# Second-layer q/k projection split by head group and partly interleaved with attention, with reordered attention items, finer projection pieces and a later-allocated result tile

A Trainium2 kernel in Tile, reviewed for correctness before it was run.

## The reference

~~~python
import numpy as np
import jax
import jax.numpy as jnp
def _softmax(x, axis=-1):
    return jax.nn.softmax(x, axis=axis)
def _gelu(x):
    return jax.nn.gelu(x, approximate=True)
def _silu(x):
    return jax.nn.silu(x)
def _sigmoid(x):
    return jax.nn.sigmoid(x)
def _layernorm(x, axis=-1, eps=1e-5):
    m = jnp.mean(x, axis=axis, keepdims=True)
    v = jnp.var(x, axis=axis, keepdims=True)
    return (x - m) / jnp.sqrt(v + eps)
def _scatter_add(tgt, idx, src, axis=0):
    return tgt.at[idx].add(src)
def _segment_sum(src, seg, n):
    return jax.ops.segment_sum(src, seg, n)
kernel_name = 'mk_conv_seq_d2_conv_nchw256_a28961'
def setup_inputs(seed: int = 0):
    np.random.seed(seed)
    _w = jnp.asarray
    def _rec_inputs():
        import jax
        import jax.numpy as jnp
        _gk = jax.random.key(seed)
        x = -0.0002928 + 1 * jax.random.normal(jax.random.fold_in(_gk, 1), (16, 256, 32, 32), jnp.float32)
        return x
    x = _rec_inputs()
    def _L0_conv_setup():
        import jax, jax.numpy as jnp
        import numpy as np
        N_HEADS = 4
        D_K = 64
        SCALE = D_K ** (-0.5)
        key = jax.random.key(seed)
        k1, k2, k3, k4, k5 = jax.random.split(key, 5)
        B, C, H, W = (16, 256, 32, 32)
        x = jax.random.normal(k1, (B, C, H, W), dtype=jnp.float32)
        w_proj = jax.random.normal(k2, (C, N_HEADS * D_K * 3), dtype=jnp.float32) * C ** (-0.5)
        b_proj = jax.random.normal(k3, (N_HEADS * D_K * 3,), dtype=jnp.float32) * 0.02
        w_out = jax.random.normal(k4, (N_HEADS * D_K, C), dtype=jnp.float32) * (N_HEADS * D_K) ** (-0.5)
        b_out = jax.random.normal(k5, (C,), dtype=jnp.float32) * 0.02
        return {'x': x, 'w_proj': w_proj, 'b_proj': b_proj, 'w_out': w_out, 'b_out': b_out}
    _L0_conv_all = _L0_conv_setup()
    _L0_conv_in = {k: v for k, v in _L0_conv_all.items() if k in ('w_proj', 'b_proj', 'w_out', 'b_out', )}
    del _L0_conv_all
    def _L1_conv_setup():
        import jax, jax.numpy as jnp
        import numpy as np
        GROUPS = 32
        HEADS = 8
        EPS = 1e-05
        def group_norm(x, w, b):
            B, C, H, W = x.shape
            xg = x.reshape(B, GROUPS, C // GROUPS * H * W)
            mu = xg.mean(-1, keepdims=True)
            var = xg.var(-1, keepdims=True)
            xn = ((xg - mu) / jnp.sqrt(var + EPS)).reshape(B, C, H, W)
            return xn * w[None, :, None, None] + b[None, :, None, None]
        def attention(x, qkv_w, proj_w, proj_b, phys_bias):
            B, C, H, W = x.shape
            hd = C // HEADS
            scale = hd ** (-0.5)
            xs = x.reshape(B, C, H * W).transpose(0, 2, 1)
            qkv = xs @ qkv_w.T
            qkv = qkv.reshape(B, H * W, 3, HEADS, hd).transpose(2, 0, 3, 1, 4)
            q, k, v = (qkv[0], qkv[1], qkv[2])
            attn = jnp.einsum('bhnd,bhmd->bhnm', q, k) * scale + phys_bias
            attn = jax.nn.softmax(attn, axis=-1)
            out = jnp.einsum('bhnm,bhmd->bhnd', attn, v)
            out = out.transpose(0, 2, 1, 3).reshape(B, H * W, C)
            out = out @ proj_w.T + proj_b
            return out.transpose(0, 2, 1).reshape(B, C, H, W)
        key = jax.random.key(seed)
        ks = jax.random.split(key, 6)
        C, hid = (256, 1024)
        s = lambda n: 1.0 / np.sqrt(n)
        return {'x': jax.random.normal(ks[0], (2, C, 64, 64), jnp.float32), 'gn1_w': jnp.ones((C,), jnp.float32), 'gn1_b': jnp.zeros((C,), jnp.float32), 'gn2_w': jnp.ones((C,), jnp.float32), 'gn2_b': jnp.zeros((C,), jnp.float32), 'qkv_w': jax.random.normal(ks[1], (3 * C, C), jnp.float32) * s(C), 'proj_w': jax.random.normal(ks[2], (C, C), jnp.float32) * s(C), 'proj_b': jnp.zeros((C,), jnp.float32), 'phys_bias': jnp.zeros((1, HEADS, 1, 1), jnp.float32), 'mlp_w1': jax.random.normal(ks[3], (hid, C), jnp.float32) * s(C), 'mlp_b1': jnp.zeros((hid,), jnp.float32), 'mlp_w2': jax.random.normal(ks[4], (C, hid), jnp.float32) * s(hid), 'mlp_b2': jnp.zeros((C,), jnp.float32)}
    _L1_conv_all = _L1_conv_setup()
    _L1_conv_in = {k: v for k, v in _L1_conv_all.items() if k in ('gn1_w', 'gn1_b', 'gn2_w', 'gn2_b', 'qkv_w', 'proj_w', 'proj_b', 'phys_bias', 'mlp_w1', 'mlp_b1', 'mlp_w2', 'mlp_b2', )}
    del _L1_conv_all
    return {
        "x": x,
        "L0_conv_w_proj": _L0_conv_in["w_proj"],
        "L0_conv_b_proj": _L0_conv_in["b_proj"],
        "L0_conv_w_out": _L0_conv_in["w_out"],
        "L0_conv_b_out": _L0_conv_in["b_out"],
        "L1_conv_gn1_w": _L1_conv_in["gn1_w"],
        "L1_conv_gn1_b": _L1_conv_in["gn1_b"],
        "L1_conv_gn2_w": _L1_conv_in["gn2_w"],
        "L1_conv_gn2_b": _L1_conv_in["gn2_b"],
        "L1_conv_qkv_w": _L1_conv_in["qkv_w"],
        "L1_conv_proj_w": _L1_conv_in["proj_w"],
        "L1_conv_proj_b": _L1_conv_in["proj_b"],
        "L1_conv_phys_bias": _L1_conv_in["phys_bias"],
        "L1_conv_mlp_w1": _L1_conv_in["mlp_w1"],
        "L1_conv_mlp_b1": _L1_conv_in["mlp_b1"],
        "L1_conv_mlp_w2": _L1_conv_in["mlp_w2"],
        "L1_conv_mlp_b2": _L1_conv_in["mlp_b2"],
    }
def reference(x, L0_conv_w_proj, L0_conv_b_proj, L0_conv_w_out, L0_conv_b_out, L1_conv_gn1_w, L1_conv_gn1_b, L1_conv_gn2_w, L1_conv_gn2_b, L1_conv_qkv_w, L1_conv_proj_w, L1_conv_proj_b, L1_conv_phys_bias, L1_conv_mlp_w1, L1_conv_mlp_b1, L1_conv_mlp_w2, L1_conv_mlp_b2):
    import jax
    import jax.numpy as jnp
    def _L0_conv_ref(x, w_proj, b_proj, w_out, b_out):
        import jax, jax.numpy as jnp
        import numpy as np
        N_HEADS = 4
        D_K = 64
        SCALE = D_K ** (-0.5)
        B, C, H, W = x.shape
        S = H * W
        xs = x.reshape(B, C, S).transpose(0, 2, 1)
        qkv = (xs @ w_proj + b_proj).reshape(B, S, N_HEADS, 3 * D_K)
        q, k, v = jnp.split(qkv, 3, axis=-1)
        attn = jnp.einsum('bihd,bjhd->bijh', q, k) * SCALE
        attn = jax.nn.softmax(attn, axis=2)
        res = jnp.einsum('bijh,bjhd->bihd', attn, v).reshape(B, S, N_HEADS * D_K)
        res = res @ w_out + b_out + xs
        return res.transpose(0, 2, 1).reshape(B, C, H, W)
    def _L1_conv_ref(x, gn1_w, gn1_b, gn2_w, gn2_b, qkv_w, proj_w, proj_b, phys_bias, mlp_w1, mlp_b1, mlp_w2, mlp_b2):
        import jax, jax.numpy as jnp
        import numpy as np
        GROUPS = 32
        HEADS = 8
        EPS = 1e-05
        def group_norm(x, w, b):
            B, C, H, W = x.shape
            xg = x.reshape(B, GROUPS, C // GROUPS * H * W)
            mu = xg.mean(-1, keepdims=True)
            var = xg.var(-1, keepdims=True)
            xn = ((xg - mu) / jnp.sqrt(var + EPS)).reshape(B, C, H, W)
            return xn * w[None, :, None, None] + b[None, :, None, None]
        def attention(x, qkv_w, proj_w, proj_b, phys_bias):
            B, C, H, W = x.shape
            hd = C // HEADS
            scale = hd ** (-0.5)
            xs = x.reshape(B, C, H * W).transpose(0, 2, 1)
            qkv = xs @ qkv_w.T
            qkv = qkv.reshape(B, H * W, 3, HEADS, hd).transpose(2, 0, 3, 1, 4)
            q, k, v = (qkv[0], qkv[1], qkv[2])
            attn = jnp.einsum('bhnd,bhmd->bhnm', q, k) * scale + phys_bias
            attn = jax.nn.softmax(attn, axis=-1)
            out = jnp.einsum('bhnm,bhmd->bhnd', attn, v)
            out = out.transpose(0, 2, 1, 3).reshape(B, H * W, C)
            out = out @ proj_w.T + proj_b
            return out.transpose(0, 2, 1).reshape(B, C, H, W)
        x = x + attention(group_norm(x, gn1_w, gn1_b), qkv_w, proj_w, proj_b, phys_bias)
        h = group_norm(x, gn2_w, gn2_b)
        h = jnp.einsum('oc,bchw->bohw', mlp_w1, h) + mlp_b1[None, :, None, None]
        h = jax.nn.gelu(h, approximate=False)
        h = jnp.einsum('oc,bchw->bohw', mlp_w2, h) + mlp_b2[None, :, None, None]
        return x + h
    def _gn(v, G=32, eps=1e-5):
        B_, C_, H_, W_ = v.shape
        g = v.reshape(B_, G, C_ // G, H_, W_)
        m = jnp.mean(g, axis=(2, 3, 4), keepdims=True)
        s = jnp.var(g, axis=(2, 3, 4), keepdims=True)
        return ((g - m) / jnp.sqrt(s + eps)).reshape(v.shape)
    def _ln_c(v, eps=1e-6):
        m = jnp.mean(v, axis=1, keepdims=True)
        s = jnp.var(v, axis=1, keepdims=True)
        return (v - m) / jnp.sqrt(s + eps)
    def _ln_t(v, eps=1e-5):
        m = jnp.mean(v, axis=-1, keepdims=True)
        s = jnp.var(v, axis=-1, keepdims=True)
        return (v - m) / jnp.sqrt(s + eps)
    def _to_tokens(v):
        B_, C_, H_, W_ = v.shape
        return v.reshape(B_, C_, H_ * W_).transpose(0, 2, 1)
    def _from_tokens(t, like):
        B_, C_, H_, W_ = like.shape
        return t.transpose(0, 2, 1).reshape(B_, C_, H_, W_)
    x = _L0_conv_ref(x, L0_conv_w_proj, L0_conv_b_proj, L0_conv_w_out, L0_conv_b_out)
    x = _L1_conv_ref(x, L1_conv_gn1_w, L1_conv_gn1_b, L1_conv_gn2_w, L1_conv_gn2_b, L1_conv_qkv_w, L1_conv_proj_w, L1_conv_proj_b, L1_conv_phys_bias, L1_conv_mlp_w1, L1_conv_mlp_b1, L1_conv_mlp_w2, L1_conv_mlp_b2)
    return x
~~~

## The kernel before

This version passed the check below.

~~~python
from contextlib import ExitStack
import concourse.bass as bass
import concourse.tile as tile
from concourse import mybir
from concourse.masks import make_identity
from concourse._compat import with_exitstack
F32 = mybir.dt.float32
I32 = mybir.dt.int32
AF = mybir.ActivationFunctionType
ALU = mybir.AluOpType
AX = mybir.AxisListType
P = 128
GROUPS = 32
EPS = 1e-5
HEADS0, D0 = 4, 64
HEADS1, D1 = 8, 32
TB = 512
DEN_MAX = 1e25
DEN_MIN = 1e-20
class Later:
    def __init__(self):
        self.queue = []
    def after(self, steps, fn):
        self.queue.append([steps, fn])
    def tick(self):
        due = []
        for q in self.queue:
            q[0] -= 1
        due = [q for q in self.queue if q[0] <= 0]
        self.queue = [q for q in self.queue if q[0] > 0]
        for _, fn in due:
            fn()
    def flush(self):
        while self.queue:
            self.tick()
@with_exitstack
def kernel_body(
    ctx: ExitStack,
    tc: tile.TileContext,
    x: bass.AP,
    w_proj: bass.AP,
    b_proj: bass.AP,
    w_out: bass.AP,
    b_out: bass.AP,
    gn1_w: bass.AP,
    gn1_b: bass.AP,
    gn2_w: bass.AP,
    gn2_b: bass.AP,
    qkv_wT: bass.AP,
    proj_wT: bass.AP,
    proj_b: bass.AP,
    phys_bias: bass.AP,
    mlp_w1T: bass.AP,
    mlp_b1: bass.AP,
    mlp_w2T: bass.AP,
    mlp_b2: bass.AP,
    out: bass.AP,
):
    nc = tc.nc
    B, C, S = x.shape
    HID = mlp_w1T.shape[1]
    CC = C // P
    SB = S // P
    NT = S // TB
    HC = HID // P
    GSZ = C // GROUPS
    const = ctx.enter_context(tc.tile_pool(name="const", bufs=1))
    wp = const.tile([P, CC, 3, HEADS0, D0], F32, name="wp")
    for t in (1, 0, 2):
        for cc in range(CC):
            nc.scalar.dma_start(
                wp[:, cc, t],
                w_proj[cc * P : (cc + 1) * P, :].rearrange(
                    "p (h t d) -> p t h d", t=3, d=D0
                )[:, t],
            )
    bp = b_proj.rearrange("(g i t d) -> i t d g", i=2, t=3, d=D0)
    bqk = const.tile([P, 2, HEADS0 // 2], F32, name="bqk")
    for i in range(2):
        for t in range(2):
            nc.gpsimd.dma_start(bqk[i * D0 : (i + 1) * D0, t, :], bp[i, t])
    bv = const.tile([P, HEADS0, D0], F32, name="bv")
    nc.gpsimd.dma_start(
        bv,
        b_proj.rearrange("(h t d) -> t h d", t=3, d=D0)[2].partition_broadcast(P),
    )
    pb = const.tile([P, HEADS1], F32, name="pb")
    nc.gpsimd.dma_start(pb, phys_bias.partition_broadcast(P))
    def load_vec(v, n, name):
        t = const.tile([P, n], F32, name=name)
        nc.gpsimd.dma_start(t, v.rearrange("(c p) -> p c", p=P))
        return t
    bo = load_vec(b_out, CC, "bo")
    g1w = load_vec(gn1_w, CC, "g1w")
    g1b = load_vec(gn1_b, CC, "g1b")
    g2w = load_vec(gn2_w, CC, "g2w")
    g2b = load_vec(gn2_b, CC, "g2b")
    pjb = load_vec(proj_b, CC, "pjb")
    m1b = load_vec(mlp_b1, HC, "m1b")
    m2b = load_vec(mlp_b2, CC, "m2b")
    def load_mat(w, name):
        k, n = w.shape
        t = const.tile([P, k // P, n], F32, name=name)
        nc.scalar.dma_start(t, w.rearrange("(c p) n -> p c n", p=P))
        return t
    wo = load_mat(w_out, "wo")
    wq = load_mat(qkv_wT, "wq")
    wpj = load_mat(proj_wT, "wpj")
    w1 = load_mat(mlp_w1T, "w1")
    w2 = load_mat(mlp_w2T, "w2")
    ident = const.tile([P, P], F32, name="ident")
    make_identity(nc, ident)
    gind = const.tile([P, P // GSZ], F32, name="gind")
    nc.vector.tensor_reduce(
        gind, ident.rearrange("p (g j) -> p g j", j=GSZ), AX.X, ALU.add
    )
    gavg = const.tile([P, P // GSZ, GSZ], F32, name="gavg")
    nc.vector.tensor_scalar(
        gavg,
        gind.unsqueeze(2).to_broadcast([P, P // GSZ, GSZ]),
        1.0 / GSZ,
        None,
        ALU.mult,
    )
    gavg = gavg.rearrange("p g j -> p (g j)")
    mhalf = const.tile([P, CC], F32, name="mhalf")
    nc.gpsimd.memset(mhalf, -0.5)
    ones = const.tile([P, D0], F32, name="ones")
    nc.gpsimd.memset(ones, 1.0)
    ebias = const.tile([P, HEADS1], F32, name="ebias")
    nc.scalar.activation(ebias, pb, AF.Exp)
    eones = const.tile([P, HEADS1, D1], F32, name="eones")
    nc.vector.tensor_copy(eones, ebias.unsqueeze(2).to_broadcast([P, HEADS1, D1]))
    in_range = const.tile([P, 1], I32, name="in_range")
    with ExitStack() as first:
        first_pass(
            first, tc, x, out,
            dict(
                wp=wp, bqk=bqk, bv=bv, pb=pb, bo=bo, g1w=g1w, g1b=g1b, g2w=g2w,
                g2b=g2b, pjb=pjb, m1b=m1b, m2b=m2b, wo=wo, wq=wq, wpj=wpj, w1=w1,
                w2=w2, ident=ident, gavg=gavg, mhalf=mhalf, ones=ones, eones=eones,
                in_range=in_range,
            ),
        )
    good = nc.values_load(in_range[0:1, 0:1], min_val=0, max_val=1)
    with tc.If(good == 0):
        with ExitStack() as again:
            general_pass(
                again, tc, x, out,
                dict(
                    wp=wp, bqk=bqk, bv=bv, pb=pb, bo=bo, g1w=g1w, g1b=g1b, g2w=g2w,
                    g2b=g2b, pjb=pjb, m1b=m1b, m2b=m2b, wo=wo, wq=wq, wpj=wpj, w1=w1,
                    w2=w2, ident=ident, gavg=gavg, mhalf=mhalf,
                ),
            )
def first_pass(ctx, tc, x, out, k):
    nc = tc.nc
    B, C, S = x.shape
    CC, SB, NT = C // P, S // P, S // TB
    HC = k["w1"].shape[2] // P
    later = Later()
    act = ctx.enter_context(tc.tile_pool(name="act", bufs=1))
    work = ctx.enter_context(tc.tile_pool(name="work", bufs=2))
    small = ctx.enter_context(tc.tile_pool(name="small", bufs=2))
    ps_s = ctx.enter_context(
        tc.tile_pool(name="ps_s", bufs=3, space=bass.MemoryType.PSUM)
    )
    ps_a = ctx.enter_context(
        tc.tile_pool(name="ps_a", bufs=2, space=bass.MemoryType.PSUM)
    )
    def wide(name):
        return ps_s.tile([P, 2, TB], F32, tag="s", name=name)
    def bank(name):
        return ps_a.tile([P, TB], F32, tag="acc", name=name)
    blocks = 2 * B * NT * CC
    dsum = act.tile([P, blocks], F32, name="dsum")
    lsum = act.tile([P, blocks], F32, name="lsum")
    block = iter(range(blocks))
    def load_x(b):
        t = act.tile([P, CC, S], F32, tag="x", name=f"x_{b}", bufs=3)
        for cc in range(CC):
            nc.sync.dma_start(t[:, cc, :], x[b, cc * P : (cc + 1) * P, :])
        return t
    cols = [P]
    def product(o, w, r, **flags):
        for c0 in range(0, P, cols[0]):
            sl = slice(c0, c0 + cols[0])
            nc.tensor.matmul(o[sl], w[:, sl], r, **flags)
    def attention(layer, b, D, qT, kT, v_of, ones_of, scale, project):
        key = f"{layer}_{b}"
        G = P // D
        items = [(t, c) for t in range(NT) for c in range(CC)]
        units = [(i, kb) for i in range(len(items)) for kb in range(SB)]
        per = 6 // G
        steps = [units[n : n + per] for n in range(0, len(units), per)]
        res = act.tile([P, CC, S], F32, tag="res", name=f"res_{key}")
        accs, held, sums = {}, {}, {}
        def scores(i, kb):
            t, c = items[i]
            tiles = [wide(f"s_{key}_{i}_{kb}_{n}") for n in range(G // 2)]
            for g in range(G):
                nc.tensor.matmul(
                    tiles[g // 2][:, g % 2, :],
                    kT[g * D : (g + 1) * D, c, kb * P : (kb + 1) * P],
                    qT[g * D : (g + 1) * D, c, t * TB : (t + 1) * TB],
                    start=True,
                    stop=True,
                )
            es = []
            for n, s in enumerate(tiles):
                e = work.tile(
                    [P, 2, TB], F32, tag="e", name=f"e_{key}_{i}_{kb}_{n}", bufs=8
                )
                nc.scalar.activation(e, s, AF.Exp, scale=scale)
                es.append(e)
            return i, kb, es
        def weigh(i, kb, es):
            t, c = items[i]
            if kb == 0:
                accs[i] = bank(f"acc_{key}_{i}")
            for g in range(G):
                nc.tensor.matmul(
                    accs[i][g * D : (g + 1) * D, :],
                    v_of(c * G + g, kb),
                    es[g // 2][:, g % 2, :],
                    start=(kb == 0),
                    stop=(kb == SB - 1),
                )
            if kb == 0:
                held[i] = es
                return
            if kb == 1:
                sums[i] = [
                    work.tile([P, 2, TB], F32, tag="es", name=f"es_{key}_{i}_{n}", bufs=4)
                    for n in range(G // 2)
                ]
            for n, e in enumerate(es):
                d = sums[i][n]
                nc.vector.tensor_add(d, held[i][n] if kb == 1 else d, e)
            if kb == SB - 1:
                r = res[:, c, t * TB : (t + 1) * TB]
                nc.scalar.copy(r, accs.pop(i))
                later.after(2, lambda: normalise(i, r))
        def normalise(i, r):
            t, c = items[i]
            den = bank(f"den_{key}_{i}")
            for g in range(G):
                nc.tensor.matmul(
                    den[g * D : (g + 1) * D, :],
                    ones_of(c * G + g),
                    sums[i][g // 2][:, g % 2, :],
                    start=True,
                    stop=True,
                )
            at = next(block)
            d = work.tile([P, TB], F32, tag="d", name=f"d_{key}_{i}", bufs=1)
            nc.scalar.activation(
                d, den, AF.Identity, accum_out=dsum[:, at : at + 1]
            )
            nc.scalar.activation(
                den, den, AF.Exp, scale=-1.0 / DEN_MIN, accum_out=lsum[:, at : at + 1]
            )
            nc.vector.reciprocal(d, d)
            nc.vector.tensor_mul(r, r, d)
            if c == CC - 1:
                later.after(3, lambda: project(t, res))
        cols[0] = D
        pending = []
        for step in steps:
            now = [scores(*u) for u in step]
            for p in pending:
                weigh(*p)
            pending = now
            yield
        for p in pending:
            weigh(*p)
        yield
        cols[0] = P
    def out_proj(key, w, nk, src, bias, xs, t, stats):
        ps = wide(f"{key}_{t}")
        for co in range(CC):
            for kc in range(nk):
                product(
                    ps[:, co, :],
                    w[:, kc, co * P : (co + 1) * P],
                    src(kc),
                    start=(kc == 0),
                    stop=(kc == nk - 1),
                )
        for co in range(CC):
            y = xs[:, co, t * TB : (t + 1) * TB]
            nc.vector.scalar_tensor_tensor(
                y, ps[:, co, :], bias[:, co : co + 1], y, ALU.add, ALU.add
            )
            if stats is not None:
                nc.vector.bn_stats(stats[:, co, t, :], y)
    def group_norm(key, src, stats, gw, gb, y):
        st = {}
        def means():
            mv = small.tile([P, CC, 2], F32, tag="mv", name=f"mv_{key}")
            for cc in range(CC):
                nc.vector.bn_aggr(mv[:, cc, :], stats[:, cc].rearrange("p t k -> p (t k)"))
            mean_c = small.tile([P, CC], F32, tag="mean_c", name=f"mean_c_{key}")
            nc.vector.tensor_copy(mean_c, mv[:, :, 0])
            st.update(mv=mv, mean_c=mean_c)
            later.after(1, variances)
        def variances():
            ps = bank(f"gm_{key}")
            product(ps[:, :CC], k["gavg"], st["mean_c"], start=True, stop=True)
            mean = small.tile([P, CC], F32, tag="mean", name=f"mean_{key}")
            nc.vector.tensor_copy(mean, ps[:, :CC])
            dv = small.tile([P, CC], F32, tag="dv", name=f"dv_{key}")
            nc.vector.tensor_sub(dv, st["mean_c"], mean)
            nc.vector.tensor_mul(dv, dv, dv)
            tv = small.tile([P, CC], F32, tag="tv", name=f"tv_{key}")
            nc.vector.tensor_add(tv, dv, st["mv"][:, :, 1])
            st.update(mean=mean, tv=tv)
            later.after(1, apply)
        def apply():
            ps = bank(f"gv_{key}")
            product(ps[:, :CC], k["gavg"], st["tv"], start=True, stop=True)
            rstd = small.tile([P, CC], F32, tag="rstd", name=f"rstd_{key}")
            nc.vector.tensor_scalar(rstd, ps[:, :CC], EPS, None, ALU.add)
            nc.gpsimd.tensor_tensor(rstd, rstd, k["mhalf"], ALU.pow)
            a = small.tile([P, CC], F32, tag="ga", name=f"ga_{key}")
            nc.vector.tensor_mul(a, rstd, gw)
            ma = small.tile([P, CC], F32, tag="gma", name=f"gma_{key}")
            nc.vector.tensor_mul(ma, st["mean"], a)
            c = small.tile([P, CC], F32, tag="gc", name=f"gc_{key}")
            nc.vector.tensor_sub(c, gb, ma)
            for t in range(NT):
                sl = slice(t * TB, (t + 1) * TB)
                for cc in range(CC):
                    nc.vector.tensor_scalar(
                        y[:, cc, sl], src[:, cc, sl],
                        a[:, cc : cc + 1], c[:, cc : cc + 1], ALU.mult, ALU.add,
                    )
        means()
    def qkv(key, D, src, weights, b_qk, b_v, v_op, qT, kT, v_dst):
        def qk(ch, which, dst):
            ps = wide(f"qk_{key}_{ch}_{which}")
            for t in range(NT):
                for cc in range(CC):
                    product(
                        ps[:, t, :],
                        weights(cc, which)[:, ch * P : (ch + 1) * P],
                        src[:, cc, t * TB : (t + 1) * TB],
                        start=(cc == 0),
                        stop=(cc == CC - 1),
                    )
            d = dst[:, ch, :].rearrange("p (t s) -> p t s", t=NT)
            if b_qk is None:
                nc.scalar.copy(d, ps)
            else:
                nc.scalar.activation(
                    d, ps, AF.Identity, bias=b_qk[:, which, ch : ch + 1]
                )
        def v(half):
            ps = wide(f"v_{key}_{half}")
            n = SB // 2
            for i in range(n):
                sb = half * n + i
                o = ps[:, i // 2, (i % 2) * C : (i % 2 + 1) * C]
                for cc in range(CC):
                    product(
                        o,
                        src[:, cc, sb * P : (sb + 1) * P],
                        weights(cc, 2),
                        start=(cc == 0),
                        stop=(cc == CC - 1),
                    )
            H = C // D
            nc.vector.tensor_tensor(
                v_dst[:, half * n : (half + 1) * n],
                ps.rearrange("p a (b h d) -> p (a b) h d", b=2, d=D),
                b_v.unsqueeze(1).to_broadcast([P, n, H, D]),
                v_op,
            )
        pieces = []
        for ch in range(CC):
            pieces.append(lambda ch=ch: qk(ch, 1, kT))
            pieces.append(lambda ch=ch: qk(ch, 0, qT))
        return pieces + [lambda: v(0), lambda: v(1)]
    def qkv_0(b, xb):
        q = act.tile([P, CC, S], F32, tag="q0", name=f"q0_{b}")
        kk = act.tile([P, CC, S], F32, tag="k0", name=f"k0_{b}")
        v = act.tile([P, SB, HEADS0, D0], F32, tag="v0", name=f"v0_{b}")
        return (q, kk, v), qkv(
            f"a{b}", D0, xb,
            lambda cc, which: k["wp"][:, cc, which].rearrange("p h d -> p (h d)"),
            k["bqk"], k["bv"], ALU.add, q, kk, v,
        )
    def qkv_1(b, xn):
        q = act.tile([P, CC, S], F32, tag="q1", name=f"q1_{b}")
        kk = act.tile([P, CC, S], F32, tag="k1", name=f"k1_{b}")
        v = act.tile([P, SB, HEADS1, D1], F32, tag="v1", name=f"v1_{b}")
        return (q, kk, v), qkv(
            f"b{b}", D1, xn,
            lambda cc, which: k["wq"][:, cc, which * C : (which + 1) * C],
            None, k["eones"], ALU.mult, q, kk, v,
        )
    def attention_0(b, qkv_tiles, xb, norm):
        q, kk, v = qkv_tiles
        stats = small.tile([P, CC, NT, 6], F32, tag="st0", name=f"st0_{b}", bufs=2)
        def project(t, res):
            out_proj(
                f"o{b}", k["wo"], CC,
                lambda kc: res[:, kc, t * TB : (t + 1) * TB],
                k["bo"], xb, t, stats,
            )
            if t == NT - 1:
                norm(stats)
        return attention(
            "a", b, D0, q, kk, lambda h, kb: v[:, kb, h], lambda h: k["ones"],
            float(D0) ** -0.5, project,
        )
    def attention_1(b, qkv_tiles, xb, norm):
        q, kk, v = qkv_tiles
        stats = small.tile([P, CC, NT, 6], F32, tag="st1", name=f"st1_{b}", bufs=2)
        def project(t, res):
            out_proj(
                f"j{b}", k["wpj"], CC,
                lambda kc: res[:, kc, t * TB : (t + 1) * TB],
                k["pjb"], xb, t, stats,
            )
            if t == NT - 1:
                norm(stats)
        return attention(
            "b", b, D1, q, kk, lambda h, kb: v[:, kb, h], lambda h: k["eones"][:, h],
            float(D1) ** -0.5, project,
        )
    def mlp(b, xb, hn):
        gs = {}
        def hidden(t, hp):
            ps = wide(f"m1_{b}_{t}_{hp}")
            for n in range(2):
                hc = 2 * hp + n
                for cc in range(CC):
                    nc.tensor.matmul(
                        ps[:, n, :],
                        k["w1"][:, cc, hc * P : (hc + 1) * P],
                        hn[:, cc, t * TB : (t + 1) * TB],
                        start=(cc == 0),
                        stop=(cc == CC - 1),
                    )
                g = work.tile([P, TB], F32, tag="g", name=f"g_{b}_{t}_{hc}", bufs=16)
                nc.scalar.activation(
                    g, ps[:, n, :], AF.Gelu, bias=k["m1b"][:, hc : hc + 1]
                )
                gs[t, hc] = g
        def reduce(t, co, half):
            n = TB // 2
            ps = wide(f"m2_{b}_{t}_{co}_{half}")[:, 0, :n]
            for hc in range(HC):
                product(
                    ps,
                    k["w2"][:, hc, co * P : (co + 1) * P],
                    gs[t, hc][:, half * n : (half + 1) * n],
                    start=(hc == 0),
                    stop=(hc == HC - 1),
                )
            y = xb[:, co, t * TB + half * n : t * TB + (half + 1) * n]
            nc.vector.scalar_tensor_tensor(
                y, ps, k["m2b"][:, co : co + 1], y, ALU.add, ALU.add
            )
            if half:
                nc.sync.dma_start(
                    out[b, co * P : (co + 1) * P, t * TB : (t + 1) * TB],
                    xb[:, co, t * TB : (t + 1) * TB],
                )
        return (
            [lambda t=t, hp=hp: hidden(t, hp) for t in range(NT) for hp in range(HC // 2)],
            [
                lambda t=t, co=co, half=half: reduce(t, co, half)
                for t in range(NT) for co in range(CC) for half in range(2)
            ],
        )
    def run(stage, fill=None):
        for n, _ in enumerate(stage):
            later.tick()
            if fill and n in fill:
                fill[n]()
    def run_pieces(pieces):
        for piece in pieces:
            piece()
            later.tick()
    xs = {0: load_x(0)}
    tiles0, first_qkv = qkv_0(0, xs[0])
    run_pieces(first_qkv)
    hidden, outputs = [], []
    for b in range(B):
        if b + 1 < B:
            xs[b + 1] = load_x(b + 1)
        xn = act.tile([P, CC, S], F32, tag="res", name=f"xn_{b}")
        run(
            attention_0(
                b, tiles0, xs[b],
                lambda st, b=b, xn=xn: group_norm(
                    f"g{b}", xs[b], st, k["g1w"], k["g1b"], xn
                ),
            )
        )
        first_qkv = []
        if b + 1 < B:
            tiles0, first_qkv = qkv_0(b + 1, xs[b + 1])
        run_pieces(first_qkv if b == 0 else hidden)
        later.flush()
        fill = outputs + (first_qkv if b > 0 else [])
        last = NT * CC * SB - 1
        tiles1, second_qkv = qkv_1(b, xn)
        run_pieces(second_qkv)
        hn = act.tile([P, CC, S], F32, tag="gn", name=f"hn_{b}")
        run(
            attention_1(
                b, tiles1, xs[b],
                lambda st, b=b, hn=hn: group_norm(
                    f"h{b}", xs[b], st, k["g2w"], k["g2b"], hn
                ),
            ),
            {n * last // max(len(fill) - 1, 1): piece for n, piece in enumerate(fill)},
        )
        hidden, outputs = mlp(b, xs[b], hn)
    later.flush()
    run_pieces(hidden + outputs)
    ok = small.tile([P, 2], F32, name="ok", bufs=1)
    for j, (what, most) in enumerate(((dsum, DEN_MAX), (lsum, 1e-6))):
        top = small.tile([P, 1], F32, tag="top", name=f"top_{j}")
        nc.vector.tensor_reduce(top, what, AX.X, ALU.add)
        nc.vector.tensor_scalar(ok[:, j : j + 1], top, most, None, ALU.is_le)
    both = small.tile([P, 1], F32, name="both", bufs=1)
    nc.vector.tensor_mul(both, ok[:, 0:1], ok[:, 1:2])
    row = bank("ok_row")
    nc.tensor.transpose(row[0:1, :P], both, k["ident"])
    least = small.tile([P, 1], F32, name="least", bufs=1)
    nc.vector.tensor_reduce(least[0:1], row[0:1, :P], AX.X, ALU.min)
    nc.vector.tensor_copy(k["in_range"][0:1], least[0:1])
def general_pass(ctx, tc, x, out, k):
    nc = tc.nc
    B, C, S = x.shape
    CC, SB, NT, QT = C // P, S // P, S // TB, TB // P
    HC = k["w1"].shape[2] // P
    act = ctx.enter_context(tc.tile_pool(name="g_act", bufs=1))
    work = ctx.enter_context(tc.tile_pool(name="g_work", bufs=2))
    small = ctx.enter_context(tc.tile_pool(name="g_small", bufs=2))
    ps_s = ctx.enter_context(
        tc.tile_pool(name="g_ps_s", bufs=2, space=bass.MemoryType.PSUM)
    )
    ps_m = ctx.enter_context(
        tc.tile_pool(name="g_ps_m", bufs=4, space=bass.MemoryType.PSUM)
    )
    pbs = small.tile([P, HEADS1], F32, name="pbs", bufs=1)
    nc.vector.tensor_scalar(pbs, k["pb"], float(D1) ** 0.5, None, ALU.mult)
    def mm_tile(name):
        return ps_m.tile([P, TB], F32, tag="mm", name=name)
    def attention(key, H, D, qA, kA, vA, scale, bias, resT):
        nb = H // qA.shape[1]
        per = P // D
        for t in range(NT):
            tb = slice(t * TB, (t + 1) * TB)
            for h in range(H):
                lo, sl = (h % nb) * 64, h // nb
                nm = small.tile([P, QT], F32, tag="nm", name=f"nm_{key}_{t}_{h}")
                for j in range(QT):
                    qb = t * QT + j
                    s = ps_s.tile([P, NT, TB], F32, tag="s", name=f"m_{key}_{t}_{h}_{j}")
                    for u in range(NT):
                        nc.tensor.matmul(
                            s[:, u, :],
                            qA[lo : lo + D, sl, qb * P : (qb + 1) * P],
                            kA[lo : lo + D, sl, u * TB : (u + 1) * TB],
                            start=True,
                            stop=True,
                        )
                    nc.vector.tensor_reduce(
                        nm[:, j : j + 1], s, AX.XY, ALU.max, negate=True
                    )
                row = mm_tile(f"row_{key}_{t}_{h}")
                for j in range(QT):
                    nc.tensor.transpose(
                        row[0:1, j * P : (j + 1) * P], nm[:, j : j + 1], k["ident"]
                    )
                d = qA[lo + D : lo + D + 1, sl, tb]
                if bias is None:
                    nc.vector.tensor_copy(d, row[0:1, :])
                else:
                    nc.vector.tensor_scalar(
                        d, row[0:1, :], pbs[0:1, h : h + 1], None, ALU.subtract
                    )
                acc = mm_tile(f"acc_{key}_{t}_{h}")
                for kb in range(SB):
                    s = ps_s.tile([P, NT, TB], F32, tag="s", name=f"w_{key}_{t}_{h}_{kb}")
                    nc.tensor.matmul(
                        s[:, 0, :],
                        kA[lo : lo + D + 1, sl, kb * P : (kb + 1) * P],
                        qA[lo : lo + D + 1, sl, tb],
                        start=True,
                        stop=True,
                    )
                    e = work.tile([P, TB], F32, tag="e", name=f"e_{key}_{t}_{h}_{kb}")
                    nc.scalar.activation(
                        e, s[:, 0, :], AF.Exp, scale=scale,
                        bias=0.0 if bias is None else bias[:, h : h + 1],
                    )
                    nc.tensor.matmul(
                        acc[: 2 * D, :],
                        vA[:, kb, h].rearrange("p o d -> p (o d)"),
                        e,
                        start=(kb == 0),
                        stop=(kb == SB - 1),
                    )
                rden = work.tile([P, TB], F32, tag="rden", name=f"rden_{key}_{t}_{h}")
                nc.vector.reciprocal(rden[:D, :], acc[D : 2 * D, :])
                r0 = (h % per) * D
                nc.vector.tensor_mul(
                    resT[r0 : r0 + D, h // per, tb], acc[:D, :], rden[:D, :]
                )
    def out_proj(key, w, nk, src, bias, xs, t, stats):
        for co in range(CC):
            ps = mm_tile(f"{key}_{t}_{co}")
            for kc in range(nk):
                nc.tensor.matmul(
                    ps,
                    w[:, kc, co * P : (co + 1) * P],
                    src(kc),
                    start=(kc == 0),
                    stop=(kc == nk - 1),
                )
            y = xs[:, co, t * TB : (t + 1) * TB]
            nc.vector.scalar_tensor_tensor(
                y, ps, bias[:, co : co + 1], y, ALU.add, ALU.add
            )
            if stats is not None:
                nc.vector.bn_stats(stats[:, co, t, :], y)
    def group_norm(key, src, stats, gw, gb):
        def tiny(name):
            return small.tile([P, CC], F32, tag=name, name=f"{name}_{key}")
        mv = small.tile([P, CC, 2], F32, tag="mv", name=f"mv_{key}")
        for cc in range(CC):
            nc.vector.bn_aggr(mv[:, cc, :], stats[:, cc].rearrange("p t k -> p (t k)"))
        mean_c, mean, dv, sq, tv = (tiny(n) for n in ("mean_c", "mean", "dv", "sq", "tv"))
        ve, rstd, a, ma, c = (tiny(n) for n in ("ve", "rstd", "a", "ma", "c"))
        nc.vector.tensor_copy(mean_c, mv[:, :, 0])
        ps = mm_tile(f"gm_{key}")
        nc.tensor.matmul(ps[:, :CC], k["gavg"], mean_c, start=True, stop=True)
        nc.vector.tensor_copy(mean, ps[:, :CC])
        nc.vector.tensor_sub(dv, mean_c, mean)
        nc.vector.tensor_mul(sq, dv, dv)
        nc.vector.tensor_add(tv, sq, mv[:, :, 1])
        ps2 = mm_tile(f"gv_{key}")
        nc.tensor.matmul(ps2[:, :CC], k["gavg"], tv, start=True, stop=True)
        nc.vector.tensor_scalar(ve, ps2[:, :CC], EPS, None, ALU.add)
        nc.gpsimd.tensor_tensor(rstd, ve, k["mhalf"], ALU.pow)
        nc.vector.tensor_mul(a, rstd, gw)
        nc.vector.tensor_mul(ma, mean, a)
        nc.vector.tensor_sub(c, gb, ma)
        y = act.tile([P, CC, S], F32, tag="gn", name=f"gn_{key}")
        for cc in range(CC):
            nc.vector.tensor_scalar(
                y[:, cc, :], src[:, cc, :],
                a[:, cc : cc + 1], c[:, cc : cc + 1], ALU.mult, ALU.add,
            )
        return y
    def qkv(key, H, D, src, weights, b_qk, b_v):
        nb, per = (1, 2) if D == 64 else (2, 4)
        qA = act.tile([P, H // nb, S], F32, tag="qA", name=f"qA_{key}")
        kA = act.tile([P, H // nb, S], F32, tag="kA", name=f"kA_{key}")
        vA = act.tile([P, SB, H, 2, D], F32, tag="vA", name=f"vA_{key}")
        for i in range(nb):
            nc.gpsimd.memset(kA[i * 64 + D : i * 64 + D + 1], 1.0)
        nc.gpsimd.memset(vA[:, :, :, 1, :], 1.0)
        for ch in range(CC):
            for which, dst in ((0, qA), (1, kA)):
                for t in range(NT):
                    ps = mm_tile(f"qk_{key}_{ch}_{which}_{t}")
                    for cc in range(CC):
                        nc.tensor.matmul(
                            ps,
                            weights(cc, which)[:, ch * P : (ch + 1) * P],
                            src[:, cc, t * TB : (t + 1) * TB],
                            start=(cc == 0),
                            stop=(cc == CC - 1),
                        )
                    for i in range(per):
                        h = ch * per + i
                        lo = (h % nb) * 64
                        d = dst[lo : lo + D, h // nb, t * TB : (t + 1) * TB]
                        p = ps[i * D : (i + 1) * D, :]
                        if b_qk is None:
                            nc.vector.tensor_copy(d, p)
                        else:
                            bias = b_qk[i * D : (i + 1) * D, which, ch : ch + 1]
                            nc.vector.tensor_scalar(d, p, bias, None, ALU.add)
        for sb in range(SB):
            ps = mm_tile(f"v_{key}_{sb}")
            for cc in range(CC):
                nc.tensor.matmul(
                    ps[:, :C],
                    src[:, cc, sb * P : (sb + 1) * P],
                    weights(cc, 2),
                    start=(cc == 0),
                    stop=(cc == CC - 1),
                )
            psv = ps[:, :C].rearrange("p (h d) -> p h d", d=D)
            if b_v is None:
                nc.vector.tensor_copy(vA[:, sb, :, 0, :], psv)
            else:
                nc.vector.tensor_tensor(vA[:, sb, :, 0, :], psv, b_v, ALU.add)
        return qA, kA, vA
    with tc.For_i(0, B, 1) as b:
        xb = act.tile([P, CC, S], F32, tag="x", name="gx")
        nc.sync.dma_start(
            xb, x[bass.ds(b, 1)].rearrange("o (c p) s -> p (o c) s", p=P)
        )
        res = act.tile([P, CC, S], F32, tag="res", name="gres")
        st = small.tile([P, CC, NT, 6], F32, tag="st", name="gst0")
        attention(
            "ga", HEADS0, D0,
            *qkv(
                "ga", HEADS0, D0, xb,
                lambda cc, which: k["wp"][:, cc, which].rearrange("p h d -> p (h d)"),
                k["bqk"], k["bv"],
            ),
            float(D0) ** -0.5, None, res,
        )
        for t in range(NT):
            out_proj(
                "go", k["wo"], CC, lambda kc: res[:, kc, t * TB : (t + 1) * TB],
                k["bo"], xb, t, st,
            )
        xn = group_norm("gg", xb, st, k["g1w"], k["g1b"])
        res1 = act.tile([P, CC, S], F32, tag="res", name="gres1")
        st1 = small.tile([P, CC, NT, 6], F32, tag="st", name="gst1")
        attention(
            "gb", HEADS1, D1,
            *qkv(
                "gb", HEADS1, D1, xn,
                lambda cc, which: k["wq"][:, cc, which * C : (which + 1) * C],
                None, None,
            ),
            float(D1) ** -0.5, k["pb"], res1,
        )
        for t in range(NT):
            out_proj(
                "gj", k["wpj"], CC, lambda kc: res1[:, kc, t * TB : (t + 1) * TB],
                k["pjb"], xb, t, st1,
            )
        hn = group_norm("gh", xb, st1, k["g2w"], k["g2b"])
        for t in range(NT):
            g = act.tile([P, HC, TB], F32, tag="g", name=f"gg_{t}")
            for hc in range(HC):
                ps = mm_tile(f"gm1_{t}_{hc}")
                for cc in range(CC):
                    nc.tensor.matmul(
                        ps,
                        k["w1"][:, cc, hc * P : (hc + 1) * P],
                        hn[:, cc, t * TB : (t + 1) * TB],
                        start=(cc == 0),
                        stop=(cc == CC - 1),
                    )
                nc.scalar.activation(
                    g[:, hc, :], ps, AF.Gelu, bias=k["m1b"][:, hc : hc + 1]
                )
            out_proj("gm2", k["w2"], HC, lambda kc: g[:, kc, :], k["m2b"], xb, t, None)
        nc.sync.dma_start(
            out[bass.ds(b, 1)].rearrange("o (c p) s -> p (o c) s", p=P), xb
        )
def kernel(**inputs):
    import numpy as _np
    import concourse.bacc as _bacc
    import concourse.tile as _tile
    from concourse import mybir as _mybir
    from concourse.bass_utils import run_bass_kernel_spmd as _run
    x = _np.asarray(inputs["x"])
    B, C, H, W = x.shape
    given = {"x": x.reshape(B, C, H * W)}
    for name in (
        "L0_conv_w_proj", "L0_conv_b_proj", "L0_conv_w_out", "L0_conv_b_out",
        "L1_conv_gn1_w", "L1_conv_gn1_b", "L1_conv_gn2_w", "L1_conv_gn2_b",
        "L1_conv_qkv_w", "L1_conv_proj_w", "L1_conv_proj_b", "L1_conv_phys_bias",
        "L1_conv_mlp_w1", "L1_conv_mlp_b1", "L1_conv_mlp_w2", "L1_conv_mlp_b2",
    ):
        a = _np.asarray(inputs[name])
        if name in ("L1_conv_qkv_w", "L1_conv_proj_w", "L1_conv_mlp_w1", "L1_conv_mlp_w2"):
            a = a.T
        elif name == "L1_conv_phys_bias":
            a = a.reshape(-1)
        given[name] = a
    nc = _bacc.Bacc("TRN2", target_bir_lowering=False, num_devices=1)
    arrays, args = {}, []
    for name, a in given.items():
        a = _np.ascontiguousarray(a)
        arrays[f"in_{name}_dram"] = a
        args.append(nc.dram_tensor(f"in_{name}_dram", a.shape, _mybir.dt.from_np(a.dtype), kind="ExternalInput").ap())
    args.append(nc.dram_tensor("out_0_dram", (B, C, H * W), F32, kind="ExternalOutput").ap())
    with _tile.TileContext(nc) as tc:
        kernel_body(tc, *args)
    r = _run(nc, [arrays], core_ids=[0])
    return r.results[0]["out_0_dram"].reshape(B, C, H, W)
~~~

## The change

The change shortens the serial stretch between the first group norm and the second attention. Projections are cut into one-bank pieces, and only the q/k pieces of channel chunk 0 and all of v run before `attention_1`. The chunk 1 pieces join the filler work that runs between attention steps. Items of the eight-head layer are sorted by chunk so that chunk 0 is consumed first, and the `res` tile is requested only when its first result is ready, so that `xn` can stay live in the shared slot while the late pieces read it.

~~~diff
--- before.py
+++ after.py
@@ -189,12 +189,14 @@
     def attention(layer, b, D, qT, kT, v_of, ones_of, scale, project):
         key = f"{layer}_{b}"
         G = P // D
         items = [(t, c) for t in range(NT) for c in range(CC)]
+        if G > 2:
+            items.sort(key=lambda tc: tc[1])
         units = [(i, kb) for i in range(len(items)) for kb in range(SB)]
         per = 6 // G
         steps = [units[n : n + per] for n in range(0, len(units), per)]
-        res = act.tile([P, CC, S], F32, tag="res", name=f"res_{key}")
+        res = []
         accs, held, sums = {}, {}, {}
         def scores(i, kb):
             t, c = items[i]
             tiles = [wide(f"s_{key}_{i}_{kb}_{n}") for n in range(G // 2)]
@@ -237,9 +239,11 @@
             for n, e in enumerate(es):
                 d = sums[i][n]
                 nc.vector.tensor_add(d, held[i][n] if kb == 1 else d, e)
             if kb == SB - 1:
-                r = res[:, c, t * TB : (t + 1) * TB]
+                if not res:
+                    res.append(act.tile([P, CC, S], F32, tag="res", name=f"res_{key}"))
+                r = res[0][:, c, t * TB : (t + 1) * TB]
                 nc.scalar.copy(r, accs.pop(i))
                 later.after(2, lambda: normalise(i, r))
         def normalise(i, r):
             t, c = items[i]
@@ -262,9 +266,9 @@
             )
             nc.vector.reciprocal(d, d)
             nc.vector.tensor_mul(r, r, d)
             if c == CC - 1:
-                later.after(3, lambda: project(t, res))
+                later.after(3, lambda: project(t, res[0]))
         cols[0] = D
         pending = []
         for step in steps:
             now = [scores(*u) for u in step]
@@ -336,52 +340,50 @@
                         a[:, cc : cc + 1], c[:, cc : cc + 1], ALU.mult, ALU.add,
                     )
         means()
     def qkv(key, D, src, weights, b_qk, b_v, v_op, qT, kT, v_dst):
-        def qk(ch, which, dst):
-            ps = wide(f"qk_{key}_{ch}_{which}")
-            for t in range(NT):
-                for cc in range(CC):
-                    product(
-                        ps[:, t, :],
-                        weights(cc, which)[:, ch * P : (ch + 1) * P],
-                        src[:, cc, t * TB : (t + 1) * TB],
-                        start=(cc == 0),
-                        stop=(cc == CC - 1),
-                    )
-            d = dst[:, ch, :].rearrange("p (t s) -> p t s", t=NT)
+        def qk(ch, which, t):
+            ps = wide(f"qk_{key}_{ch}_{which}_{t}")[:, 0]
+            for cc in range(CC):
+                product(
+                    ps,
+                    weights(cc, which)[:, ch * P : (ch + 1) * P],
+                    src[:, cc, t * TB : (t + 1) * TB],
+                    start=(cc == 0),
+                    stop=(cc == CC - 1),
+                )
+            d = (kT if which else qT)[:, ch, t * TB : (t + 1) * TB]
             if b_qk is None:
                 nc.scalar.copy(d, ps)
             else:
                 nc.scalar.activation(
                     d, ps, AF.Identity, bias=b_qk[:, which, ch : ch + 1]
                 )
-        def v(half):
-            ps = wide(f"v_{key}_{half}")
-            n = SB // 2
-            for i in range(n):
-                sb = half * n + i
-                o = ps[:, i // 2, (i % 2) * C : (i % 2 + 1) * C]
+        def v(n):
+            ps = wide(f"v_{key}_{n}")[:, 0]
+            for i in range(2):
+                sb = 2 * n + i
                 for cc in range(CC):
                     product(
-                        o,
+                        ps[:, i * C : (i + 1) * C],
                         src[:, cc, sb * P : (sb + 1) * P],
                         weights(cc, 2),
                         start=(cc == 0),
                         stop=(cc == CC - 1),
                     )
-            H = C // D
             nc.vector.tensor_tensor(
-                v_dst[:, half * n : (half + 1) * n],
-                ps.rearrange("p a (b h d) -> p (a b) h d", b=2, d=D),
-                b_v.unsqueeze(1).to_broadcast([P, n, H, D]),
+                v_dst[:, 2 * n : 2 * n + 2],
+                ps.rearrange("p (b h d) -> p b h d", b=2, d=D),
+                b_v.unsqueeze(1).to_broadcast([P, 2, C // D, D]),
                 v_op,
             )
-        pieces = []
-        for ch in range(CC):
-            pieces.append(lambda ch=ch: qk(ch, 1, kT))
-            pieces.append(lambda ch=ch: qk(ch, 0, qT))
-        return pieces + [lambda: v(0), lambda: v(1)]
+        return (
+            [
+                lambda ch=ch, which=which, t=t: qk(ch, which, t)
+                for ch in range(CC) for which in (1, 0) for t in range(NT)
+            ],
+            [lambda n=n: v(n) for n in range(SB // 2)],
+        )
     def qkv_0(b, xb):
         q = act.tile([P, CC, S], F32, tag="q0", name=f"q0_{b}")
         kk = act.tile([P, CC, S], F32, tag="k0", name=f"k0_{b}")
         v = act.tile([P, SB, HEADS0, D0], F32, tag="v0", name=f"v0_{b}")
@@ -484,11 +486,12 @@
         for piece in pieces:
             piece()
             later.tick()
     xs = {0: load_x(0)}
-    tiles0, first_qkv = qkv_0(0, xs[0])
-    run_pieces(first_qkv)
+    tiles0, (first_qk, first_v) = qkv_0(0, xs[0])
+    run_pieces(first_qk + first_v)
     hidden, outputs = [], []
+    last = NT * CC * SB - 1
     for b in range(B):
         if b + 1 < B:
             xs[b + 1] = load_x(b + 1)
         xn = act.tile([P, CC, S], F32, tag="res", name=f"xn_{b}")
@@ -499,17 +502,18 @@
                     f"g{b}", xs[b], st, k["g1w"], k["g1b"], xn
                 ),
             )
         )
-        first_qkv = []
+        first = []
         if b + 1 < B:
-            tiles0, first_qkv = qkv_0(b + 1, xs[b + 1])
-        run_pieces(first_qkv if b == 0 else hidden)
+            tiles0, (first_qk, first_v) = qkv_0(b + 1, xs[b + 1])
+            first = first_qk + first_v
+        run_pieces(first if b == 0 else hidden)
         later.flush()
-        fill = outputs + (first_qkv if b > 0 else [])
-        last = NT * CC * SB - 1
-        tiles1, second_qkv = qkv_1(b, xn)
-        run_pieces(second_qkv)
+        tiles1, (qk, v) = qkv_1(b, xn)
+        n = len(qk) // CC
+        run_pieces(qk[:n] + v)
+        fill = qk[n:] + outputs + (first if b > 0 else [])
         hn = act.tile([P, CC, S], F32, tag="gn", name=f"hn_{b}")
         run(
             attention_1(
                 b, tiles1, xs[b],
~~~

## The check

The check is the build for the chip, then a run in the instruction-level simulator with its race detector on. The run must end, and the outputs must be finite and agree with the reference within bounds. The ways it can end:

A. it passes
B. a data race: two accesses to the same memory (SBUF, PSUM or DRAM) that nothing orders, a PSUM bank conflict among them
C. a semaphore race: a wait that different increments can meet, or an increment or clear that is not ordered with a wait and can change what the wait sees
D. deadlock or hang: instructions wait on each other for ever, whether the build finds the cycle, the simulator stops, or the run times out
E. NaN or inf turns up in an output or on the way
F. wrong values: finite, but they differ from the reference by more than the check allows
G. a read of memory that was never written or still holds another tile's data, or an access out of bounds
H. the build refuses the kernel: no space, an operand or instruction that the hardware rules do not allow, or a check of the builder such as low-precision accumulation
I. the chip stops the program with an error

## The review, before the run

Sizes: B=16, CC=2, NT=2, SB=8, HC=8. In the second layer D=32 and G=4, so `per = 6 // G` is 1. That gives 32 score steps plus one draining step, and `last` is 31.

**Filler positions (least trusted).** `qkv_1` yields eight q/k pieces. `qk[:n]` with n=4 runs chunk 0, and `qk[n:]` leaves four chunk 1 pieces: k t0, k t1, q t0, q t1. They are placed by the unchanged `n * last // max(len(fill) - 1, 1)`.
- b=1..14: the fill has 4+8+12 = 24 pieces, so the four land at steps 0, 1, 2, 4. This is early enough.
- b=15: the fill has 4+8 = 12 pieces, so they land at 0, 2, 5, 8. This is tight: step 8 is also where item 0 first writes `res`. The piece at 8 needs only an "s" slot, so it can go ahead of that copy.
- b=0: `outputs` is empty and `first` is excluded, so the fill is the four pieces alone. They land at 0, 10, 20, 31.

**Shared "res" slot at b=0.** `xn_0` and `res_b_0` have tag "res" in `act`, a pool with bufs=1. Asking for `res` late changes nothing by itself, because the slot is taken at the first write. That write is `nc.scalar.copy(r, accs.pop(i))` for item 0, in step 8. It needs `xn_0` released, which needs every reader of `xn_0`, including the q t1 piece at step 31.

Whether that piece can run early:
- The "acc" tag has two banks. First writes in code order are acc_0 (step 1), acc_1 (step 9), den_0 (after step 9), and later acc_2. acc_0 and acc_1 are freed only by copies into `res`, so den_0 and acc_2 get no bank.
- Without acc_2, the `weigh` matmuls of units 16 onward cannot run. Their exp tiles fill the eight "e" slots at units 16 to 19, and the exps of unit 20 wait.
- The three "s" slots then hold unit 20's two tiles and the step 20 piece. The step 31 piece takes its "s" tile after those of units 21 to 31, so it never starts.
- The output projection of t=0, near step 29, also takes a `wide` tile ahead of the step 31 piece, and it reads `res`.

The cycle is: `res` waits for `xn_0`, `xn_0` waits for the step 31 piece, that piece waits for "s" slots, those wait for "e", "e" waits for acc_2, and acc_2 waits for copies into `res`. Reordering ready work cannot break it. The slot scheduler should find it during the build.

**Read before write at b=0.** The same spacing breaks the data. Sorted items are (0,0), (1,0), (0,1), (1,1), so chunk 1 scores start at step 16. They read `qT[..., 1, 0:512]`, which is written only at step 20, and units 16 to 20 come before it. All of item 3, units 24 to 31, reads the t=1 half before the step 31 write. If the kernel were scheduled, that would be a read of memory that was never written. This shows only in a run, after the build.

**Checked and safe.**
- Sorting: `project(t, ...)` fires at c == 1, and both sorted orders finish chunk 0 of that t first.
- Layer 0 keeps its item order, and its projections are complete before attention starts.
- `wide(...)[:, 0]` is one 2 KiB bank. The two v column groups in it run one after the other, so the second start does not disturb an unfinished sum (the Trainium skill, "PSUM — Partial Sum Buffer", says a start clears accumulate bits across the bank's written quadrants, not data).
- `"p (b h d) -> p b h d"` covers 512 columns and matches `v_dst[:, 2 * n : 2 * n + 2]`.
- `cols[0]` is 32 during fills, and `product` slices columns and output partitions consistently.
- The lambdas bind ch, which, t and n by default arguments. `res[0]` exists before `normalise` runs.
- PSUM use is 3×2 + 2 = 8 banks, unchanged. The arithmetic is unchanged too.
- No hand-written semaphores exist, so there are no counts to mismatch.

Chances: A 4%, B 1%, C 1%, D 78%, E 5%, F 2%, G 7%, H 2%, I 0%.

Forecast: D.

## The result

The version deadlocked.

~~~text
DeadlockException: Deadlock detected!
Tile x_3_2833 (needed by I-2834, InstDMACopy from kernel.py::182) is waiting for a slot of tag 'x' of pool 'act' (bufs=3); all of that tag's slots are held by x_0_135, x_1_197, x_2_1266.
Tile res_b_0_803 (needed by I-804, InstTensorCopy from kernel.py::246) is waiting for a slot of tag 'res' of pool 'act' (bufs=1); all of that tag's slots are held by xn_0_200.
Tile den_b_0_0_820 (needed by I-821, InstMatmult from kernel.py::252) is waiting for a slot of tag 'acc' of pool 'ps_a' (bufs=2); all of that tag's slots are held by acc_b_0_0_684, acc_b_0_1_815.
Tile es_b_0_2_0_994 (needed by I-996, InstTensorTensor from kernel.py::241) is waiting for a slot of tag 'es' of pool 'work' (bufs=4); all of that tag's slots are held by es_b_0_0_0_703, es_b_0_0_1_704, es_b_0_1_0_844, es_b_0_1_1_845.
Tile e_b_0_2_4_0_1020 (needed by I-1021, InstActivation from kernel.py::216) is waiting for a slot of tag 'e' of pool 'work' (bufs=8); all of that tag's slots are held by e_b_0_2_0_0_944, e_b_0_2_0_1_946, e_b_0_2_1_0_961, e_b_0_2_1_1_963, e_b_0_2_2_0_986, e_b_0_2_2_1_988, e_b_0_2_3_0_1004, e_b_0_2_3_1_1006.
Tile s_b_0_2_5_1_1041 (needed by I-1044, InstMatmult from kernel.py::204) is waiting for a slot of tag 's' of pool 'ps_s' (bufs=3); all of that tag's slots are held by s_b_0_2_4_0_1014, s_b_0_2_4_1_1015, s_b_0_2_5_0_1040.
If the tiles on a line above must be live at the same time, raise bufs= for their tag or give some of them another tag.
  line 799, in kernel: with _tile.TileContext(nc) as tc:
~~~

## The repair

A later version passed the same check. Against the failing version:

~~~diff
--- before.py
+++ after.py
@@ -196,6 +196,8 @@
         per = 6 // G
         steps = [units[n : n + per] for n in range(0, len(units), per)]
         res = []
+        if G == 2:
+            res.append(act.tile([P, CC, S], F32, tag="res", name=f"res_{key}"))
         accs, held, sums = {}, {}, {}
         def scores(i, kb):
             t, c = items[i]
@@ -298,7 +300,7 @@
             )
             if stats is not None:
                 nc.vector.bn_stats(stats[:, co, t, :], y)
-    def group_norm(key, src, stats, gw, gb, y):
+    def group_norm(key, src, stats, gw, gb, tag, out_tile):
         st = {}
         def means():
             mv = small.tile([P, CC, 2], F32, tag="mv", name=f"mv_{key}")
@@ -332,6 +334,8 @@
             nc.vector.tensor_mul(ma, st["mean"], a)
             c = small.tile([P, CC], F32, tag="gc", name=f"gc_{key}")
             nc.vector.tensor_sub(c, gb, ma)
+            y = act.tile([P, CC, S], F32, tag=tag, name=f"gn_{key}")
+            out_tile.append(y)
             for t in range(NT):
                 sl = slice(t * TB, (t + 1) * TB)
                 for cc in range(CC):
@@ -441,7 +445,7 @@
                     nc.tensor.matmul(
                         ps[:, n, :],
                         k["w1"][:, cc, hc * P : (hc + 1) * P],
-                        hn[:, cc, t * TB : (t + 1) * TB],
+                        hn[0][:, cc, t * TB : (t + 1) * TB],
                         start=(cc == 0),
                         stop=(cc == CC - 1),
                     )
@@ -494,12 +498,12 @@
     for b in range(B):
         if b + 1 < B:
             xs[b + 1] = load_x(b + 1)
-        xn = act.tile([P, CC, S], F32, tag="res", name=f"xn_{b}")
+        xn = []
         run(
             attention_0(
                 b, tiles0, xs[b],
                 lambda st, b=b, xn=xn: group_norm(
-                    f"g{b}", xs[b], st, k["g1w"], k["g1b"], xn
+                    f"g{b}", xs[b], st, k["g1w"], k["g1b"], "res", xn
                 ),
             )
         )
@@ -509,19 +513,22 @@
             first = first_qk + first_v
         run_pieces(first if b == 0 else hidden)
         later.flush()
-        tiles1, (qk, v) = qkv_1(b, xn)
+        tiles1, (qk, v) = qkv_1(b, xn[0])
         n = len(qk) // CC
         run_pieces(qk[:n] + v)
-        fill = qk[n:] + outputs + (first if b > 0 else [])
-        hn = act.tile([P, CC, S], F32, tag="gn", name=f"hn_{b}")
+        fill = dict(zip((0, 1, 2, 4), qk[n:]))
+        rest = outputs + (first if b > 0 else [])
+        for m, piece in enumerate(rest):
+            fill[5 + m * (last - 5) // (len(rest) - 1)] = piece
+        hn = []
         run(
             attention_1(
                 b, tiles1, xs[b],
                 lambda st, b=b, hn=hn: group_norm(
-                    f"h{b}", xs[b], st, k["g2w"], k["g2b"], hn
+                    f"h{b}", xs[b], st, k["g2w"], k["g2b"], "gn", hn
                 ),
             ),
-            {n * last // max(len(fill) - 1, 1): piece for n, piece in enumerate(fill)},
+            fill,
         )
         hidden, outputs = mlp(b, xs[b], hn)
     later.flush()
~~~

## Which parts matter

Each of these was run through the same check:

- only the part of the repair at lines 199 to 199 (from `accs, held, sums = {}, {}, {}`) of the failing version: deadlocked, as before
- only the part of the repair at lines 512 to 524 (from `tiles1, (qk, v) = qkv_1(b, xn)`) of the failing version: was refused by the build ("IndexError: too many indices for AP: access pattern is 2-dimensional, but 3 were indexed /   line 514, in first_pass: run_pieces(qk[:n] + v) /   line 487, in run_pieces: piece()")
- the repair without its part at lines 199 to 199 (from `accs, held, sums = {}, {}, {}`) of the failing version: passed the check

## Why

**The fault.** In the first batch, the last reader of `xn_0` comes after the first write of `res_b_0` in the code, and both tiles need the single slot of tag "res".

The late reader comes from `fill = qk[n:] + outputs + (first if b > 0 else [])` together with the unchanged spacing `n * last // max(len(fill) - 1, 1)`. At b=0 `outputs` is empty and `first` is left out, so the fill is four pieces. With `last` = 31 they land at steps 0, 10, 20 and 31. All four read `xn_0`, and the one after step 31 computes q for chunk 1, t=1.

**Code order at b=0.** `xn_0` is written in the first group norm. `res_b_0` is first written at step 8, where `weigh` of unit 7 finishes item 0 with `nc.scalar.copy(r, accs.pop(i))`. The step 31 piece follows far behind. Delaying the `tile()` call to that copy changes nothing, because the slot is taken at the first write anyway.

**The cycle, line by line in the message.**
- `res_b_0_803` waits for `xn_0_200`, which cannot go until the step 31 piece has read it.
- `acc_b_0_0_684` and `acc_b_0_1_815` can only be copied out into `res`, so they keep both "acc" banks. `den_b_0_0_820` is next in code order and waits. acc of item 2 comes after it.
- Without den of item 0, the four "es" slots stay with items 0 and 1, and `es_b_0_2_0_994` waits.
- Item 2's exp tiles for kb 0 to 3 (units 16 to 19) need both its acc and its sums. They keep all eight "e" slots, so `e_b_0_2_4_0_1020` (unit 20) waits.
- Both score tiles of unit 20 and the first of unit 21 keep the three "s" slots. The step 31 piece also needs an "s" tile, and its turn comes after `s_b_0_2_5_1_1041`. It never runs, so `xn_0` is never released.

`x_3_2833` is a consequence. x_3 is loaded at the start of b=2, and x_0 is released only by the first batch's MLP output, behind the block.

**What the repair does.** `fill = dict(zip((0, 1, 2, 4), qk[n:]))` puts the four chunk 1 pieces at fixed steps in every batch, and everything else starts at step 5. The last read of `xn` now precedes step 8 in code order, so `res_b` waits only for work ahead of it.

This is a cure. The same lines also put the pieces ahead of step 16, where chunk 1 scores begin. In the failing version the q pieces at steps 20 and 31 come after scores that read what they write. More slots, as the message suggests, would leave that read of unwritten q in place (not run).

**What the runs of parts decide.** The early `res` for `G == 2` is neither needed nor enough: alone it deadlocked as before, and the repair without it passed.

The run with only lines 512 to 524 says nothing about the spacing. There `xn` is still a tile, so `xn[0]` drops an axis and the index fails. The list-valued `xn` and `hn` and the later `tile()` calls in `group_norm` were never separated from the new spacing. Since slots go by first write, and that order is unchanged, they should not matter. A smaller repair would then be the new `fill` alone, with `xn` and `hn` kept as tiles (not run).

**Not settled.** The unwritten q was never read in a run, because the build stopped first. At b=15 the old spacing puts a piece at step 8, just after the first write of `res`. Whether that alone would block was not reached.

## On a chip

The build stopped, so no program exists that could hang a chip. If SBUF had room to double the slot, chunk 1 scores of the first batch would read q columns before their projection writes them, and a chip would compute on whatever bytes were there; this rests on the code and was not run.

## The review in hindsight

The forecast was right. The deciding step was computing the filler positions per batch and seeing that "They land at 0, 10, 20, 31" at b=0, then setting step 31 against the first write of `res` at step 8.

Two details of the cycle were off. The review wrote that "The three "s" slots then hold unit 20's two tiles and the step 20 piece". The message names `s_b_0_2_5_0_1040` as the third holder. The step 20 piece had no dependence on the blocked tiles: its matmuls need only `xn_0`, weights and a slot, and its copy into q only has to follow earlier reads. It could finish and pass its slot on.

The review also left out the "es" tag. `sums` has `bufs=4` and two tiles per item, so items 0 and 1 fill it until their `den` matmuls run, which holds item 2's exp tiles a second way. Neither slip changes the closing of the cycle.

## What to carry to other kernels

When work that reads a tile is moved later, find its last read in code order and compare it with the first write of the next tile of the same tag; postponing the `tile()` call does not move that first write. If filler is spread by a formula over the length of a list, evaluate it for the first and last trip too, where parts of the list are empty. Pieces that produce operands for later steps of the stage they fill need a deadline checked against the first step that reads those operands, before any even spreading.
